# A change to a kernel

A Trainium2 kernel in raw Bass. Each change is traced through the code before it is run; then its result is given, and at the end why.

## The inputs

The reference program's inputs, by name, type and shape:

~~~text
x: float32 [8, 512, 512]
ctx_768: float32 [8, 77, 384]
L0_xattn_Wq: float32 [512, 512]
L0_xattn_Wk: float32 [384, 512]
L0_xattn_Wv: float32 [384, 512]
L0_xattn_Wo: float32 [512, 512]
L0_xattn_bo: float32 [512]
L0_ffn_clip_x: float32 [1]
L0_ffn_clip_down: float32 [1]
L0_ffn_w_gate: float32 [1408, 512]
L0_ffn_w_up: float32 [1408, 512]
L0_ffn_w_down: float32 [512, 1408]
~~~

## The kernel

This version passes the check below. Parts that the changes do not touch are left out, as marked.

~~~python
import concourse.bass as bass
from concourse import mybir
from contextlib import ExitStack
class Chain:
    def __init__(self, nc, ctx):
        self.nc, self.ctx = nc, ctx
        self.sems, self.count = {}, {}
        self.queue = {k: [] for k in ("pe", "act", "dve", "pool", "sp")}
        self.seen = {k: {} for k in self.queue}
    def add(self, engine, fn, waits=(), sig=None, by=1):
        need = []
        for tok in waits:
            if tok is None:
                continue
            name, value = tok
            if self.seen[engine].get(name, 0) < value:
                self.seen[engine][name] = value
                need.append((self.sems[name], value))
        sem = None
        if sig is not None:
            if sig not in self.sems:
                self.sems[sig] = self.ctx.enter_context(self.nc.semaphore(sig))
                self.count[sig] = 0
            sem = self.sems[sig]
            self.count[sig] += by
        self.queue[engine].append((need, fn, sem, by))
        return (sig, self.count[sig]) if sig is not None else None
    def dma(self, engine, out, in_, waits, sig):
        f32, f32r = mybir.dt.float32, mybir.dt.float32r
        out, in_ = (v.bitcast(f32) if v.dtype == f32r else v for v in (out, in_))
        return self.add(engine, lambda e: e.dma_start(out, in_), waits, sig, 16)
    def dma_turn(self, out, in_, waits, sig):
        return self.add("sp", lambda e: e.dma_start_transpose(out, in_), waits, sig, 16)
    def dma_add(self, out, in_, waits, sig):
        return self.add("pool", lambda e: e.dma_start(out, in_, accum_op=mybir.AluOpType.add), waits, sig, 16)
    def run(self, engine, e):
        for need, fn, sem, by in self.queue[engine]:
            for s, v in need:
                e.wait_ge(s, v)
            ins = fn(e)
            if sem is not None:
                ins.then_inc(sem, by)
class Tokens(dict):
    def get(self, key):
        return None if isinstance(key, int) and key < 0 else self[key]
def block_kernel(nc, x, xT, ctxT, Wq, Wk, Wv, Wo, bo, clip_x, clip_h, w_gate, w_up, w_down, out):
    f32, f32r, bf16 = mybir.dt.float32, mybir.dt.float32r, mybir.dt.bfloat16
    ALU, ACT, AX = mybir.AluOpType, mybir.ActivationFunctionType, mybir.AxisListType
    NB, L, H, D, I = 8, 77, 8, 512, 1408
    NT, NI = 32, 11
    HL = H * L
    MAGIC = 12582912.0
    EPS = 1e-5
    DEPTH = 6
    ctx = ExitStack()
    with ctx:
        c = Chain(nc, ctx)
        add, dma = c.add, c.dma
        def sb(stack, name, shape, dt=f32):
            return stack.enter_context(nc.sbuf_tensor(name, shape, dt))
        def dram(name, shape, dt):
            return nc.dram_tensor(name, shape, dt, kind="Internal").ap()
        vd = dram("v_halves", (NB * L, 2, D), f32)
        out_v = out.rearrange("(t p) d -> t p d", p=128)
        n2d = dram("n2_rows", (NT, 128, D), f32)
        wgud = dram("wgu_ints", (2 * I, D), bf16)
        wdd = dram("wd_ints", (D, I), bf16)
        hd = dram("h_spill", (2, 128, NI * 512), f32)
        identF = sb(ctx, "identF", [128, 128])
        identB = sb(ctx, "identB", [128, 128], bf16)
        ones = sb(ctx, "ones", [128, 128])
        bob = sb(ctx, "bob", [128, D])
        sdb = sb(ctx, "sdb", [128, D])
        r8 = sb(ctx, "r8", [128, NT])
        va = sb(ctx, "va", [128, NT])
        vb = sb(ctx, "vb", [128, NT])
        r2 = sb(ctx, "r2", [128, NT])
        mr2 = sb(ctx, "mr2", [128, NT])
        mhalf = sb(ctx, "mhalf", [128, 1])
        magic = sb(ctx, "magic", [128, 1])
        amx = sb(ctx, "amx", [128, NT])
        hmx = sb(ctx, "hmx", [128, NB * NI])
        mv1 = sb(ctx, "mv1", [128, NT, 2])
        mv2 = sb(ctx, "mv2", [128, NT, 2])
        bn1 = sb(ctx, "bn1", [128, 2, 6])
        bn2 = sb(ctx, "bn2", [128, 2, 6])
        wmx = sb(ctx, "wmx", [128, 26])
        wsc = sb(ctx, "wsc", [128, 26])
        wiv = sb(ctx, "wiv", [128, 26])
        fsc = sb(ctx, "fsc", [128, 22])
        mx8 = sb(ctx, "mx8", [128, 2, H])
        sm8 = sb(ctx, "sm8", [128, 2, H])
        rs8 = sb(ctx, "rs8", [128, 2, H])
        clips = sb(ctx, "clips", [128, 2])
        sge = sb(ctx, "sge", [128, 2])
        sgp = sb(ctx, "sgp", [128, 2])
        sg = sb(ctx, "sg", [128, 2])
        warm = sb(ctx, "warm", [1, 2])
        gcol = sb(ctx, "gcol", [128, 2])
        gtop = sb(ctx, "gtop", [128, 2])
        g2 = sb(ctx, "g2", [128, 2, 2])
        early = ExitStack()
        wqs = sb(early, "wqs", [128, 2, 4, D], f32r)
        xTr = sb(early, "xTr", [128, 4, 512])
        xTs = sb(early, "xTs", [128, 2, 4, 512], f32r)
        XR = 9
        xn = sb(early, "xn", [128, XR, D])
        wos = sb(early, "wos", [128, 2, 4, D], f32r)
        kst = sb(early, "kst", [128, NB, 4, 2 * L])
        setup = ExitStack()
        wkr = sb(setup, "wkr", [128, 3, D])
        ctr = sb(setup, "ctr", [128, 3, NB * L])
        wqr = sb(setup, "wqr", [128, 4, D])
        wks = sb(setup, "wks", [128, 2, 3, D], f32r)
        wor = sb(setup, "wor", [128, 4, D])
        wvr = sb(setup, "wvr", [128, 3, D])
        sb(setup, "unused", [128, 776])
        vst = sb(setup, "vst", [128, 2, 2, D], f32r)
        wvs = sb(setup, "wvs", [128, 2, 3, D], f32r)
        cts = sb(setup, "cts", [128, 2, 3, NB * L], f32r)
        setup.close()
        late = ExitStack()
        UR = 3
        RR = 4
        P = sb(late, "P", [128, UR, HL])
        PN = sb(late, "PN", [128, 2, 640])
        qs = sb(late, "qs", [128, 2, 4, 512])
# ... lines 128 to 138 left out
        tail = ExitStack()
        wgu = sb(tail, "wgu", [128, 4 * 2 * I], bf16)
        n2b = sb(tail, "n2b", [128, 2, 4, D])
        qb = sb(tail, "qb", [128, 4, D], bf16)
        nT = sb(tail, "nT", [128, 2, 4, 4, 128], bf16)
        SR = 3
        sil = sb(tail, "sil", [128, SR, 512])
        wd = sb(tail, "wd", [128, NI, D], bf16)
        h = sb(tail, "h", [128, DEPTH, NI, 512])
        tail.close()
        QO = ctx.enter_context(nc.psum_tensor("QO", [128, 1024], f32))
        SP = ctx.enter_context(nc.psum_tensor("SP", [128, 1024], f32))
        PTP = ctx.enter_context(nc.psum_tensor("PTP", [128, 1024], f32))
        WOP = ctx.enter_context(nc.psum_tensor("WOP", [128, 512], f32))
        MI = ctx.enter_context(nc.psum_tensor("MI", [128, 512], f32))
        state = {"use": 0, "banks": [QO[:, 0:512], QO[:, 512:1024]], "free": [(), ()]}
        def three(ps, pairs):
            def fn(e):
                n = len(pairs)
                for i, (lh, ll, rh, rl) in enumerate(pairs):
                    e.matmul(ps, lh, rh, start=(i == 0), stop=False)
                    e.matmul(ps, lh, rl, start=False, stop=False)
                    m = e.matmul(ps, ll, rh, start=False, stop=(i == n - 1))
                return m
            return fn
        def qo_bank(pairs_of, width, rows, waits):
            at = state["use"] % len(state["banks"])
            state["use"] += 1
            bank = state["banks"][at][0:rows, 0:width]
            return at, bank, add("pe", three(bank, pairs_of), [*state["free"][at], *waits], "qo_mm")
        def qo_product(pairs_of, width, rows, waits, outs, out_waits):
            at, bank, t = qo_bank(pairs_of, width, rows, waits)
            for k, (view, hi, lo) in enumerate(outs(bank)):
                th = add("act", lambda e, a=hi, b=view: e.activation(a, b, ACT.Copy), [t, *out_waits],
                         "qo_hi")
                tl = add("dve", lambda e, a=lo, b=view, h_=hi: e.tensor_tensor(
                    a, b, h_.bitcast(f32), ALU.subtract), [th, *out_waits], "qo_lo")
                last = (th, tl)
            state["free"][at] = (last[1],)
            return last
        def copy(engine, dst, src, waits, sig):
            if engine == "act":
                return add("act", lambda e: e.activation(dst, src, ACT.Copy), waits, sig)
            return add(engine, lambda e: e.tensor_copy(dst, src), waits, sig)
        def less(engine, dst, a, b, waits, sig):
            return add(engine, lambda e: e.tensor_tensor(dst, a, b.bitcast(f32), ALU.subtract), waits, sig)
# ... lines 185 to 188 left out
        def load_k(k):
            dma("sp", ctr[:, k, :], ctx_v[k], [], f"ld_k{k}")
            t_lk[k] = dma("act", wkr[:, k, :], wk_v[k], [], f"ld_k{k}")
# ... lines 192 to 197 left out
        def load_xT(b, waits):
            return dma("sp", xTr[:, :, :], xT_v[:, :, b * 512:(b + 1) * 512], waits, "ld_xT")
# ... lines 200 to 203 left out
        def load_xn(n, waits):
            t_xn[n] = dma("sp", xn[:, n % XR, :], x_v[n], waits, f"ld_xn{n % XR}")
# ... lines 206 to 224 left out
        def split_k(k):
            t_ch[k] = copy("act", cts[:, 0, k, :], ctr[:, k, :], [t_lk[k]], "sp_hi")
            t_kh[k] = copy("act", wks[:, 0, k, :], wkr[:, k, :], [t_lk[k]], "sp_hi")
            t_cl[k] = less("dve", cts[:, 1, k, :], ctr[:, k, :], cts[:, 0, k, :], [t_ch[k]], "sp_lo")
            t_kw[k] = less("dve", wks[:, 1, k, :], wkr[:, k, :], wks[:, 0, k, :], [t_kh[k]], "sp_lo")
        k_banks = [QO[:, 0:512], QO[:, 512:1024], SP[:, 0:512], SP[:, 512:1024], PTP[:, 0:512],
                   PTP[:, 512:1024], MI[:, :], WOP[:, :]]
        def k_mm(m, k, which, waits):
            half, j = m // 4, m % 4
            s = slice(half * 308, half * 308 + 308)
            w = slice(j * 128, j * 128 + 128)
            def fn(e):
                for i in which:
                    r = e.matmul(k_banks[m][:, 0:308], wks[:, int(i == 1), k, w], cts[:, int(i == 2), k, s],
                                 start=(k == 0 and i == 0), stop=(k == 2 and i == 1))
                return r
            return add("pe", fn, waits, "qo_mm")
        def warm_up(e):
            for _ in range(12):
                m = e.matmul(WOP[:, 0:128], ones[:, :], ones[:, :], start=True, stop=True)
            return m
        add("pe", warm_up, [t_ones])
        split_k(0)
        wsum = [vst[:, 0, i, :].bitcast(f32) for i in range(2)]
# ... lines 249 to 253 left out
        for i, waits in ((0, [t_ch[0], t_kh[0]]), (2, [t_cl[0]]), (1, [t_kw[0]])):
            for m in range(7):
                k_mm(m, 0, (i,), waits)
        t_cs = add("pe", lambda e: e.matmul(WOP[:, :], ones[:, :], wsum[0], start=True, stop=True),
                   [t_ones, t_s1], "wq_sum")
        split_k(1)
# ... lines 260 to 263 left out
        def centre(k):
            t_wqc[k] = add("dve", lambda e: e.scalar_tensor_tensor(
                out=wqr[:, k, :], in0=WOP[:, :], scalar=-1.0 / D, in1=wqr[:, k, :],
                op0=ALU.mult, op1=ALU.add), [t_cs], "wq_c")
        def split_wq(k, engine):
            t_wqh[k] = copy("act", wqs[:, 0, k, :], wqr[:, k, :], [t_wqc[k]], "sp_hi")
            if engine is not None:
                t_wql[k] = less(engine, wqs[:, 1, k, :], wqr[:, k, :], wqs[:, 0, k, :], [t_wqh[k]],
                                "wq_lo_" + engine)
        def first_xT(k):
            t_xh0[k] = copy("act", xTs[:, 0, k, :], xTr[:, k, :], [t_xT[0]], "xT_hi")
        def first_lo(k):
            t_xl[k] = less("dve", xTs[:, 1, k, :], xTr[:, k, :], xTs[:, 0, k, :], [t_xh0[k]], "xT_lo_dve")
        t_kl = {}
        def k_out(m):
            half, j = m // 4, m % 4
            b4 = slice(4 * half, 4 * half + 4)
            for g, engine in enumerate(("act", "act" if m == 0 else "dve")):
                t_kl[m, g] = copy(engine, kst[64 * g:64 * g + 64, b4, j, L * g:L * g + L],
                                  k_banks[m][64 * g:64 * g + 64, 0:308].rearrange("p (b l) -> p b l", b=4),
                                  [t_km[m], t_kz], "K_" + engine)
# ... lines 285 to 313 left out
        def v_rows(r):
            m = min(128, NB * L - r * 128)
            w = slice(r * 128, r * 128 + m)
            pairs = [(cts[:, 0, k, w], cts[:, 1, k, w], wvs[:, 0, k, :], wvs[:, 1, k, :])
                     for k in range(3)]
            last = qo_product(pairs, 512, m, [t_wvl, t_ctxl], lambda bank: [
                (bank, vst[0:m, r % 2, 0, :], vst[0:m, r % 2, 1, :])], [t_v.get(r - 2)])
            t_v[r] = dma("sp", vd[r * 128:r * 128 + m], vst[0:m, r % 2], list(last), f"st_v{r % 2}")
# ... lines 322 to 327 left out
        def split_hi(b, k):
            t_xhs[b, k] = copy("act", xTs[:, 0, k, :], xTr[:, k, :], [t_xT[b], t_qh[b - 1, 3]], "xT_hi")
        def split_lo(b, k, engine="pool"):
            t = less(engine, xTs[:, 1, k, :], xTr[:, k, :], xTs[:, 0, k, :], [t_xhs[b, k]],
                     "xT_lo_" + engine)
            t_xTs[b] = [u for u in (t_xTs[b] if b in t_xTs else []) if u[0] != t[0]] + [t]
        def q_chunk(b, m):
            w = slice(m * 128, m * 128 + 128)
            pairs = [(wqs[:, 0, k, w], wqs[:, 1, k, w], xTs[:, 0, k, :], xTs[:, 1, k, :])
                     for k in range(4)]
            if (b, m) == (0, 0):
                at, bank = 0, state["banks"][0]
                state["use"] = 1
                for k in range(4):
                    def fn(e, k=k):
                        e.matmul(bank, pairs[k][0], pairs[k][2], start=(k == 0), stop=False)
                        e.matmul(bank, pairs[k][0], pairs[k][3], start=False, stop=False)
                        return e.matmul(bank, pairs[k][1], pairs[k][2], start=False, stop=(k == 3))
                    t_qh[b, m] = add("pe", fn, [*state["free"][0], t_wql[k], t_xl[k]], "qo_mm")
            else:
                at, bank, t_qh[b, m] = qo_bank(pairs, 512, 128, [t_wql[2], t_wql[3], *t_xTs[b]])
            t_q[b] = copy("act", qs[:, b % 2, m, :], bank,
                          [t_qh[b, m], t_S.get(4 * (b - 2) + 3), t_ctxl, t_wql[2], t_wql[3]], "q_out")
            state["free"][at] = (t_q[b],)
        M0 = 64
        M1 = L - M0
        def load_vb(b):
            waits = [t_v[(b * L + L - 1) // 128], t_v[b * L // 128], t_PV.get(b - 1), t_vb["zero"]]
            for half in range(2):
                c0 = half * 64
                for part in range(2):
                    dma("sp", vbd[c0:c0 + M0, part, 0:4, c0:c0 + 64],
# ... lines 360 to 366 left out
        def S_bank(n):
            return QO if n == 30 else SP
        def S(n):
            b, t = n // 4, n % 4
            w = slice(t * 128, t * 128 + 128)
            if n == 30:
                free = [t_oss[6, 0], t_oss[6, 1]]
            else:
                free = [t_sub[29] if n == 31 else t_sub.get(n - 1)]
            if t == 1 and b > 0:
                free += [t_oss[b - 1, 2], t_oss[b - 1, 3]]
            def fn(e):
                for j in range(4):
                    o = S_bank(n)[:, (j // 2) * 512 + (j % 2) * 154:(j // 2) * 512 + (j % 2) * 154 + 154]
                    m = e.matmul(o, qs[:, b % 2, j, w], kst[:, b, j, :], start=(j % 2 == 0), stop=True,
                                 skip_group_check=True)
                return m
            t_S[n] = add("pe", fn, [t_q[b], *t_kl, *free], "S_mm")
        def S4(n):
            return S_bank(n)[:, :].rearrange("p (a c) -> p a c", a=2)[:, :, 0:308].rearrange(
                "p a (h l) -> p a h l", h=4)
        t_mx, t_ag1, t_sum, t_rec = [Tokens() for _ in range(4)]
        def soft_max(n):
            mx = mx8[:, n % 2, :].rearrange("p (a h) -> p a h", a=2)
            t_mx[n] = add("dve", lambda e: e.reduce_max(mx, S4(n), AX.X), [t_S[n], t_sub.get(n - 2)],
                          "sm_max")
        def soft_sub(n):
            u = P[:, n % UR, 0:HL].rearrange("p (a h l) -> p a h l", a=2, h=4)
            mb = mx8[:, n % 2, :].rearrange("p (a h) -> p a h", a=2).unsqueeze(3).broadcast_to(
                [128, 2, 4, L])
            t_sub[n] = add("dve", lambda e: e.tensor_tensor(u, S4(n), mb, ALU.subtract),
                           [t_mx[n], t_norm.get(n - UR), t_wkl, t_ctxl], "sm_sub")
        def soft_exp(n):
            t_exp[n] = add("act", lambda e: e.activation(P[:, n % UR, 0:HL], P[:, n % UR, 0:HL], ACT.Exp,
                                                         scale=r8[:, n:n + 1]),
                           [t_sub[n], t_r8[n]], "sm_exp")
        def soft_sum(n):
            u = P[:, n % UR, 0:HL].rearrange("p (h l) -> p h l", h=H)
            t_sum[n] = add("dve", lambda e: e.reduce_sum(sm8[:, n % 2, :], u, AX.X), [t_exp[n]], "sm_sum")
        def soft_rec(n):
            t_rec[n] = add("dve", lambda e: e.reciprocal(rs8[:, n % 2, :], sm8[:, n % 2, :]),
                           [t_sum[n], t_norm.get(n - 2)], "sm_rec")
        def soft_norm(n):
            u = P[:, n % UR, 0:HL].rearrange("p (h l) -> p h l", h=H)
            for at, l0, l1, pitch in ((0, 0, M0, 64), (512, M0, L, 16)):
                to = PN[:, n % 2, at:at + H * pitch].rearrange("p (h l) -> p h l", h=H)[:, :, 0:l1 - l0]
                rb = rs8[:, n % 2, :].unsqueeze(2).broadcast_to([128, H, l1 - l0])
                t_norm[n] = add("pool", lambda e, to=to, rb=rb, l0=l0, l1=l1: e.tensor_tensor(
                    to, u[:, :, l0:l1], rb, ALU.mult), [t_rec[n], t_PT.get(n - 2), t_pz], "sm_nrm")
        def PT_bank(n):
            return QO if n == 30 else PTP
        def PT(n):
            free = t_sub[30] if n == 30 else t_pl[29] if n == 31 else t_pl.get(n - 1)
            def fn(e):
                for k in range(5):
                    m = e.transpose(PT_bank(n)[:, k * 128:k * 128 + 128], PN[:, n % 2, k * 128:k * 128 + 128],
                                    identF[:, :])
                return m
            t_PT[n] = add("pe", fn, [t_norm[n], free, t_pz, t_idF, *t_kl], "PT")
        def PT_src(n):
            return PT_bank(n)[:, 0:640].rearrange("p (k c) -> p k c", k=5)
        def PT_high(n):
            b, t = n // 4, n % 4
            w = slice(t * 128, t * 128 + 128)
            t_ph[n] = copy("act", pts[:, 0, :, w], PT_src(n), [t_PT[n], t_PV.get(b - 1), t_wol, t_wvl], "PT_hi")
        def PT_low(n):
            w = slice(n % 4 * 128, n % 4 * 128 + 128)
            t_pl[n] = less("dve", pts[:, 1, :, w], PT_src(n), pts[:, 0, :, w], [t_ph[n]], "PT_lo")
        pv_at = {}
        def PV_rest(b):
            banks = []
            for j in range(2):
                at = state["use"] % 2
                state["use"] += 1
                banks.append((at, state["banks"][at], state["free"][at]))
            for k in range(2):
                banks.append((None, SP[:, 512 * k:512 * k + 512], (t_sub[min(4 * b + 4, NT - 1)],)))
            pv_at[b] = banks
            def fn(e):
                for i, (hv, hp) in enumerate(((0, 0), (0, 1), (1, 0))):
                    for j in range(4):
                        q = slice(32 * j, 32 * j + 32)
                        m = e.matmul(banks[j][1], vbd[q, hv, 4, :], pts[q, hp, 4, :], start=(i == 0), stop=False)
                return m
            add("pe", fn, [t_pl[4 * b + 3], t_vb[b], *(t for bank in banks for t in bank[2])], "qo_mm")
        def PV(b, j):
            at, bank, _ = pv_at[b][j]
            def fn(e):
                e.matmul(bank, vbd[:, 0, j, :], pts[:, 0, j, :], start=False, stop=False)
                e.matmul(bank, vbd[:, 0, j, :], pts[:, 1, j, :], start=False, stop=False)
                return e.matmul(bank, vbd[:, 1, j, :], pts[:, 0, j, :], start=False, stop=True)
            t_PV[b] = add("pe", fn, [], "qo_mm")
            hi, lo = os_[:, 0, j, :], os_[:, 1, j, :]
            waits = [t_Wo.get(4 * b - 1)] + t_flat
# ... lines 461 to 463 left out
            if j < 2:
                state["free"][at] = (t_oss[b, j],)
        def wo_bank(n):
            return {30: PTP[:, 0:512], 31: SP[:, 0:512]}.get(n, (WOP, MI)[n % 2][:, :])
        def wo(n):
            b, t = n // 4, n % 4
            w = slice(t * 128, t * 128 + 128)
            free = {30: t_pl[31], 31: t_oss[7, 2]}[n] if n >= 30 else t_x1.get(n - 2)
            for j in range(4):
                def fn(e, j=j):
                    e.matmul(wo_bank(n), os_[:, 0, j, w], wos[:, 0, j, :], start=(j == 0), stop=False)
                    e.matmul(wo_bank(n), os_[:, 0, j, w], wos[:, 1, j, :], start=False, stop=False)
                    return e.matmul(wo_bank(n), os_[:, 1, j, w], wos[:, 0, j, :], start=False,
                                    stop=(j == 3))
                t_Wo[n] = add("pe", fn, [t_oss[b, j] if b == 7 else t_oss[b, 1], t_wol, free, t_c], "Wo_mm")
        def first_stats(n):
            t_bn1[n] = add("dve", lambda e: e.bn_stats(out=bn1[:, n % 2, :], in_=xn[:, n % XR, :]),
                           [t_xn[n]], "st1")
        def first_aggr(n):
            t_ag1[n] = add("dve", lambda e: e.bn_aggr(out=mv1[:, n, :], in_=bn1[:, n % 2, :]),
                           [t_bn1[n]], "ag1")
        def first_scale(n):
            t1 = add("pool", lambda e: e.tensor_scalar(va[:, n:n + 1], mv1[:, n, 1:2], EPS, 64.0,
                                                       ALU.add, ALU.mult), [t_ag1[n]], "va")
            t_r8[n] = add("pool", lambda e: e.tensor_tensor(r8[:, n:n + 1], va[:, n:n + 1], mhalf[:, :],
                                                            ALU.pow), [t1, t_mh], "r8")
        def first_bias(n):
            t_xb[n] = add("pool", lambda e: e.tensor_tensor(xn[:, n % XR, :], xn[:, n % XR, :],
                                                            bob[:, :], ALU.add), [t_bn1[n], t_bo], "xb")
        def residual(n, engine="dve"):
            k = n % RR
            t_x1[n] = add(engine, lambda e: e.tensor_tensor(x1[:, k, :], wo_bank(n), xn[:, n % XR, :],
                                                           ALU.add),
                          [t_Wo[n], t_xb[n], t_x1s.get(n - RR), t_n2.get(n - RR)] + t_flat, "x1" if engine == "dve" else "x1_p")
            t_x1s[n] = dma("sp", out_v[n], x1[:, k, :], [t_x1[n]], f"st_x1_{k}")
        def second_stats(n):
            t_st2[n] = add("dve", lambda e: e.bn_stats(out=bn2[:, n % 2, :], in_=x1[:, n % RR, :]),
                           [t_x1[n]], "st2")
        def second_aggr(n):
            t_mv2[n] = add("dve", lambda e: e.bn_aggr(out=mv2[:, n, :], in_=bn2[:, n % 2, :]), [t_st2[n]],
                           "ag2")
        def second_scale(n):
            t1 = add("pool", lambda e: e.tensor_scalar(vb[:, n:n + 1], mv2[:, n, 1:2], EPS, 1.0,
                                                       ALU.add, ALU.mult), [t_mv2[n]], "vb")
            t2 = add("pool", lambda e: e.tensor_tensor(r2[:, n:n + 1], vb[:, n:n + 1], mhalf[:, :],
                                                       ALU.pow), [t1, t_mh], "r2")
            t_r2[n] = add("pool", lambda e: e.tensor_scalar(mr2[:, n:n + 1], mv2[:, n, 0:1],
                                                            r2[:, n:n + 1], -1.0, ALU.mult, ALU.mult),
                          [t2], "mr2")
        def normed(n):
            k = n % RR
            t_n2[n] = add("act", lambda e: e.activation(n2[:, k, :], x1[:, k, :], ACT.Identity,
                                                        bias=mr2[:, n:n + 1], scale=r2[:, n:n + 1]),
                          [t_r2[n], t_n2s.get(n - RR), t_am.get(n - RR)], "n2")
            t_n2s[n] = dma("sp", n2d[n], n2[:, k, :], [t_n2[n]], f"st_n2_{k}")
        def largest(n):
            t_am[n] = add("dve", lambda e: e.tensor_reduce(amx[:, n:n + 1], n2[:, n % RR, :], AX.X,
                                                           ALU.max, apply_absolute_value=True),
                          [t_n2[n]], "amx")
        def last_normed(n):
            k = n % RR
            t_n2[n] = add("dve", lambda e: e.tensor_scalar(n2[:, k, :], x1[:, k, :], mv2[:, n, 0:1], r2[:, n:n + 1],
                                                           ALU.subtract, ALU.mult),
                          [t_r2[n], t_n2s[n - RR], t_am[n - RR]], "n2_d")
            t_n2s[n] = dma("sp", n2d[n], n2[:, k, :], [t_n2[n]], f"st_n2_{k}")
# ... lines 529 to 532 left out
        W_ORDER = [*range(22)]
        for at, tile in ((4, 22), (8, 23), (12, 24), (16, 25)):
            W_ORDER.insert(at, tile)
        def w_row(i):
            i = W_ORDER[i]
            return (wg_v[i], 4) if i < 11 else (wu_v[i - 11], 4) if i < 22 else (wd_v[i - 22], NI)
        def w_load(i):
            src, n = w_row(i)
            t_wr[i] = dma("sp", wraw[:, i % 2, 0:n * 128], src, [t_wb.get(i - 2), t_wol, t_wvl],
                          f"ld_w{i % 2}")
        def w_top(i):
            v = wraw[:, i % 2, 0:w_row(i)[1] * 128]
            t_wmx[i] = add("dve", lambda e: e.tensor_reduce(wmx[:, i:i + 1], v, AX.X, ALU.max,
                                                            apply_absolute_value=True), [t_wr[i]], "w_mx")
        def w_scale(i):
            at = W_ORDER[i]
            t_wsc[i] = add("dve", lambda e: e.tensor_scalar_mul(wsc[:, at:at + 1], wmx[:, i:i + 1],
                                                                1.0 / 127.0), [t_wmx[i]], "w_sc")
        def w_inverse(i):
            t_wiv[i] = add("dve", lambda e: e.reciprocal(
                wiv[:, i:i + 1], wsc[:, W_ORDER[i]:W_ORDER[i] + 1]), [t_wsc[i]],
                           "w_iv")
        def w_round(i):
            n = w_row(i)[1]
            v = wraw[:, i % 2, 0:n * 128]
            t_wy[i] = add("act", lambda e: e.activation(v, v, ACT.Identity, bias=magic[:, :],
                                                        scale=wiv[:, i:i + 1]), [t_wiv[i], t_mg], "w_y")
        def w_integer(i):
            n = w_row(i)[1]
            v = wraw[:, i % 2, 0:n * 128]
            t_wb[i] = add("pool", lambda e: e.tensor_scalar(wint[:, i % 2, 0:n * 128], v, -MAGIC, 1.0, ALU.add,
                                                            ALU.mult), [t_wy[i], t_ws.get(i - 2)], "w_int")
            r = W_ORDER[i]
            out_ = wgud[r * 128:r * 128 + 128, :] if r < 22 else wdd[(r - 22) * 128:(r - 21) * 128, :]
            t_ws[i] = dma("sp", out_, wint[:, i % 2, 0:n * 128], [t_wb[i]], f"st_w{i % 2}")
        for k in range(3):
# ... lines 569 to 602 left out
        for n in range(4, XR):
            load_xn(n, [])
        t_sge = add("act", lambda e: e.activation(sge[:, :], clips[:, :], ACT.Exp, scale=-1.0),
                    [t_clip], "sg_e")
        t_sg = add("dve", lambda e: e.tensor_scalar_add(sgp[:, :], sge[:, :], 1.0), [t_sge], "sg_p")
        t_sg = add("dve", lambda e: e.reciprocal(sg[:, :], sgp[:, :]), [t_sg], "sg")
        DEFER = (1, 2)
        def attend(s):
# ... lines 611 to 613 left out
            def when(key, fn, *args):
                if on[key]:
                    fn(*args)
            def x_in():
                if s + 4 >= XR and s + 4 < NT:
                    load_xn(s + 4, [t_x1.get(s + 4 - XR)])
            def turned():
                PT(s)
                PT_high(s)
            if s < 26 and s != 2:
                w_load(s)
            if t == 0 and b + 2 < NB:
                t_xT[b + 2] = load_xT(b + 2, t_xTs[b + 1])
            late_low = s - 1 >= 0 and (s - 1) % 4 in DEFER
            if t == 0:
# ... lines 629 to 648 left out
                if s > 0:
                    S(s + 1)
                    soft_max(s + 1)
                    soft_sub(s + 1)
                if 1 <= b < NB:
                    load_vb(b)
                PT_high(s)
# ... lines 656 to 661 left out
            elif t < 3:
                if t == 1 and b + 1 < NB and s != 1:
                    q_chunk(b + 1, t)
                when("s", S, s + 1)
# ... lines 666 to 675 left out
                when("w", w_inverse, s - 1)
                if b + 1 < NB:
                    if t == 2 or s == 1:
                        q_chunk(b + 1, t)
# ... lines 680 to 699 left out
                when("wo", second_stats, s - 5)
                if t == 2 and 1 <= b and b + 2 < NB:
                    for k in range(4):
                        split_hi(b + 2, k)
# ... lines 704 to 708 left out
                if t not in DEFER:
                    PT_low(s)
            else:
                when("s", S, s + 1)
                when("s", soft_max, s + 1)
                if s > 3:
                    PT_low(s - 1)
                else:
                    v_rows(4)
                    PT(s)
# ... lines 719 to 722 left out
                when("s", soft_exp, s + 1)
                if s > 3 and b + 2 < NB:
                    split_lo(b + 2, 3, "dve")
                when("wo", wo, s - 5)
# ... lines 727 to 752 left out
            when("s", soft_norm, s + 1)
            more = t == 2 and b + 2 < NB
            if more:
                for k in range(2 if s == 2 else 3):
                    split_lo(b + 2, k)
                when("w", w_integer, s - 1)
            else:
                when("w", w_integer, s - 1)
                if t != 0:
# ... lines 762 to 764 left out
            if more:
                when("wo", second_scale, s - 5)
                when("x", first_scale, s + 3)
                when("x", first_bias, s + 3)
            if t == 3 and 1 <= b and b + 2 < NB:
                q_chunk(b + 2, 0)
            if s == 0:
# ... lines 772 to 775 left out
        def load_n2(b, waits):
            for tt in range(4):
                t_nl[b, tt] = dma("sp", n2b[:, b % 2, tt, :], n2d[4 * b + tt], waits, f"ld_n2b{b % 2}{tt}")
        def load_wgu(k):
            c.dma_turn(wgu[:, :].rearrange("p (k n) -> p k n", k=4)[:, k, :], wgud[:, k * 128:k * 128 + 128],
                     [t_qh[7, 3], t_ws[24], t_ws[25]], "ld_wgu")
        def last_batch():
            def second(n):
                second_stats(n)
                second_aggr(n)
                second_scale(n)
# ... lines 787 to 857 left out
        for s in range(28):
# ... lines 859 to 861 left out
            if s == 3:
                t_flat = [t_v[4], t_v[3], t_wol, ("qo_mm", c.count["qo_mm"])]
            if s == 27:
                load_wgu(0)
                load_wgu(1)
        last_batch()
        t_wgu = ("ld_wgu", c.count["ld_wgu"])
        gone = [t_S[31], t_q[7]]
        for r in range(4):
            dgt = wraw[:, 0, r * 128:r * 128 + 128]
            t_dg = add("act", lambda e, r=r, dgt=dgt: e.activation(dgt, identF[:, :], ACT.Identity,
                                                                   scale=wsc[:, 22 + r:23 + r]),
                       [t_idF, t_wsc[25], t_wb[24], t_wb[25]], "dg")
        for n in range(28, NT):
            wo(n)
            normed(n - 1)
            residual(n)
            second_stats(n)
            second_aggr(n)
            second_scale(n)
            for at in {28: (24, 25), 29: (26, 27), 30: (28,), 31: (29, 30)}[n]:
                largest(at)
            if n == 30:
                load_n2(0, gone + [t_n2s[tt] for tt in range(4)])
        add("act", lambda e: e.activation(warm[:, :], sge[0:1, :], ACT.Silu), [t_sge], "warm")
        last_normed(31)
        largest(31)
        load_n2(1, gone + [t_n2s[4 + tt] for tt in range(4)])
        def spread_scale(e):
            for r in range(4):
                m = e.matmul(QO[:, 512 + r * 128:640 + r * 128], ones[:, :], wraw[:, 0, r * 128:r * 128 + 128],
                             start=True, stop=True)
            return m
        t = add("pe", spread_scale, [t_dg, t_oss[7, 1]], "sd_mm")
        t_sdb = copy("act", sdb[:, :], QO[:, 512:1024], [t], "sdb")
        def keep_clock(n):
            def fn(e):
                for _ in range(n):
                    m = e.matmul(WOP[:, 0:128], ones[:, :], ones[:, :], start=True, stop=True)
                return m
            add("pe", fn, [t_x1[30]])
        def whole_scale(which, src, diag, diag_waits, waits, ahead, behind):
            keep_clock(ahead)
            a = add("dve", lambda e: e.tensor_reduce(gcol[:, which:which + 1], src, AX.X, ALU.max), waits,
                    "g_col")
            a = add("dve", lambda e: e.tensor_scalar_mul(diag, identF[:, :], gcol[:, which:which + 1]),
                    [a, *diag_waits], "g_dg")
            a = add("pe", lambda e: e.matmul(MI[:, 0:128], ones[:, :], diag, start=True, stop=True),
                    [a], "g_mm")
            keep_clock(behind)
            a = add("dve", lambda e: e.reduce_max(gtop[:, which:which + 1], MI[:, 0:128], AX.X), [a],
                    "g_top")
            a = add("dve", lambda e: e.tensor_scalar(g2[:, which, 0:1], gtop[:, which:which + 1],
                                                     sg[:, which:which + 1], 1.0 / 127.0, ALU.mult,
                                                     ALU.mult), [a, t_sg], "g_out")
            return add("dve", lambda e: e.reciprocal(g2[:, which, 1:2], g2[:, which, 0:1]), [a], "g_out")
        t_g1 = whole_scale(0, amx[:, :], wraw[:, 1, 0:128], [t_wb[25], t_ws[25]],
                           [("amx", c.count["amx"])], 14, 14)
        flown = [t_x1s[n] for n in range(28, 32)] + [t_n2s[n] for n in range(28, 32)]
        t_wdl = c.dma_turn(wd[:, :, :], wdd, flown + [t_g1, t_sdb, t_ws[24], t_ws[25]], "ld_wd")
        PB = PTP[:, :].bitcast(bf16)
        t_q1, t_q2, t_qt, t_nT, t_g, t_u, t_sil, t_h, t_hm = [Tokens() for _ in range(9)]
        t_qd = Tokens()
        t_xy = Tokens()
        def quant_y(b, tt):
            v = n2b[:, b % 2, tt, :]
            if b == 0 and tt == 0:
                t_xy[4 * b + tt] = add("dve", lambda e: e.tensor_scalar(
                    v, v, g2[:, 0, 1:2], MAGIC, ALU.mult, ALU.add), [t_nl[b, tt], t_g1], "x_y0")
            else:
                t_xy[4 * b + tt] = add("act", lambda e: e.activation(
                    v, v, ACT.Identity, bias=magic[:, :], scale=g2[:, 0, 1:2]), [t_nl[b, tt], t_g1], "x_y")
        def quant_top(b, tt):
            n = 4 * b + tt
            t_q1[n] = add("dve", lambda e: e.tensor_scalar(qb[:, tt, :], n2b[:, b % 2, tt, :], -MAGIC,
                                                           127.0, ALU.add, ALU.min),
                          [t_xy[n], t_qt.get(n - 4), t_g1], "x_q")
        def quant_low(b, tt):
            n = 4 * b + tt
            t_qd[n] = add("dve", lambda e: e.tensor_scalar_max(qb[:, tt, :], qb[:, tt, :], -128.0),
                          [t_q1[n]], "x_q2")
        def turn(b, tt, engine="act"):
            n = 4 * b + tt
            def fn(e):
                for k in range(4):
                    m = e.transpose(PB[:, (n % 2) * 1024 + k * 128:(n % 2) * 1024 + k * 128 + 128],
                                    qb[:, tt, k * 128:k * 128 + 128], identB[:, :])
                return m
            t_qt[n] = add("pe", fn, [t_qd[n], t_nT.get(n - 2)], "x_tr")
            t_nT[n] = copy(engine, nT[:, b % 2, tt, :, :],
                           PB[:, (n % 2) * 1024:(n % 2) * 1024 + 512].rearrange("p (k c) -> p k c", k=4),
                           [t_qt[n], t_u.get((b - 2) * NI + NI - 1), t_g1],
                           "x_T_" + engine)
        def turn_group(b):
            t = c.dma_turn(nT[:, b % 2].rearrange("p t k c -> p (t k) c"), qb[:, :, :].rearrange("p t d -> p (t d)"),
                           [t_qd[4 * b + 3], t_u.get((b - 2) * NI + NI - 1)], "x_turn")
            for tt in range(4):
                t_qt[4 * b + tt] = t_nT[4 * b + tt] = t
        def ffn(b, ic):
            n = b * NI + ic
            wv_ = wgu[:, :].rearrange("p (k n) -> p k n", k=4)
            gp = QO[:, (n % 2) * 512:(n % 2) * 512 + 512]
            up = SP[:, (n % 2) * 512:(n % 2) * 512 + 512]
            def prod(ps, col):
                def fn(e):
                    for k in range(4):
                        m = e.matmul(ps, wv_[:, k, col:col + 128], nT[:, b % 2, :, k, :], start=(k == 0),
                                     stop=(k == 3))
                    return m
                return fn
            if n > 1:
                t_g[n] = add("pe", prod(gp, ic * 128), [t_nT[4 * b + 2], t_nT[4 * b + 3], t_sil[n - 2]], "g_mm1")
                t_u[n] = add("pe", prod(up, I + ic * 128), [t_h[n - 2]], "u_mm")
            t_sil[n] = add("act", lambda e: e.activation(sil[:, n % SR, :], gp, ACT.Silu,
                                                         scale=fsc[:, ic:ic + 1]),
                           [t_g[n], t_fs, t_h.get(n - SR)], "silu")
            hv = h[:, b % DEPTH, ic, :]
            t_h[n] = add("dve", lambda e: e.scalar_tensor_tensor(
                out=hv, in0=up, scalar=fsc[:, 11 + ic:12 + ic], in1=sil[:, n % SR, :], op0=ALU.mult,
                op1=ALU.mult), [t_u[n], t_sil[n], t_sp.get(b - DEPTH)] + (flown if b == 4 else []), "h")
            t_hm[n] = add("dve", lambda e: e.tensor_reduce(hmx[:, n:n + 1], hv, AX.X, ALU.max,
                                                           apply_absolute_value=True), [t_h[n]], "hmx")
        def first_rows(tt):
            wv_ = wgu[:, :].rearrange("p (k n) -> p k n", k=4)
            w = slice(tt * 128, tt * 128 + 128)
            for ic in range(2):
                for bank, col, into in ((QO, ic * 128, t_g), (SP, I + ic * 128, t_u)):
                    def fn(e, bank=bank, col=col, ic=ic):
                        for k in range(4):
                            m = e.matmul(bank[:, ic * 512:ic * 512 + 512][:, w], wv_[:, k, col:col + 128],
                                         nT[:, 0, tt, k, :], start=(k == 0), stop=(k == 3))
                        return m
                    into[ic] = add("pe", fn, [t_nT[tt], t_wgu, t_sdb], "g_mm1" if into is t_g else "u_mm")
        t_sp = Tokens()
        for tt in (0, 1, 2):
            quant_y(0, tt)
        for tt in (0, 1, 2):
            quant_top(0, tt)
            quant_low(0, tt)
        turn(0, 0, "act")
        turn(0, 1, "dve")
        first_rows(0)
        quant_y(0, 3)
        turn(0, 2, "act")
        first_rows(1)
        quant_top(0, 3)
        quant_low(0, 3)
        turn(0, 3, "dve")
        t_fs = add("dve", lambda e: e.tensor_scalar_mul(fsc[:, :], wsc[:, 0:22], g2[:, 0, 0:1]),
                   [t_g1], "fsc")
        first_rows(2)
        first_rows(3)
        for b in range(NB):
            for ic in range(NI):
                ffn(b, ic)
                if b + 1 < NB and ic in (0, 2, 4, 6):
                    quant_y(b + 1, ic // 2)
                    quant_top(b + 1, ic // 2)
                    quant_low(b + 1, ic // 2)
                if b + 1 < NB and ic == 6:
                    turn_group(b + 1)
            if b + 2 < NB:
                load_n2(b + 2, [t_q1[4 * b + 3]] + [t_n2s[4 * (b + 2) + tt] for tt in range(4)])
            if b < 2:
                t_sp[b] = dma("sp", hd[b], h[:, b, :, :].rearrange("p k n -> p (k n)"),
                              [t_h[b * NI + NI - 1]], f"st_h{b}")
        t_g2 = whole_scale(1, hmx[:, :], bob[:, 0:128], [t_am[31]], [("hmx", c.count["hmx"])], 8, 14)
        hq = wgu[:, :].rearrange("p (r k n) -> p r k n", r=2, k=NI)
        xo = n2b[:, :, :, :].rearrange("p a t n -> p (a t) n")
        order = [2, 3, 4, 5, 6, 7, 0, 1]
        where = {b: b % DEPTH for b in range(2, 8)}
        where[0], where[1] = 2, 3
        t_back, t_hy, t_hq, t_dn, t_om, t_oa, t_xl1, t_os = [Tokens() for _ in range(8)]
        LAST = (30, 31)
        def load_x1(m):
            n = 4 * order[m // 4] + m % 4
            t_xl1[m] = dma("sp", xo[:, 6 + m - LAST[0], :], out_v[n], [t_x1s[n], t_q1[31]], f"ld_x1b{m}")
        for m in LAST:
            load_x1(m)
        parts_of, done, halfway = {}, {}, []
        def quant_h(i, p):
            b = order[i]
            k0, k1 = parts_of[i][p]
            hv = h[:, where[b], k0:k1, :]
            qv = hq[:, i % 2, k0:k1, :]
            if i == 0 and p == 0:
                a = add("dve", lambda e: e.tensor_scalar(hv, hv, g2[:, 1, 1:2], MAGIC, ALU.mult, ALU.add),
                        [t_g2], "h_y0")
            else:
                a = add("act", lambda e: e.activation(hv, hv, ACT.Identity, bias=magic[:, :],
                                                      scale=g2[:, 1, 1:2]),
                        [t_g2] + ([t_back[b, p]] if b < 2 else []), "h_y")
            a = add("dve", lambda e: e.tensor_scalar(qv, hv, -MAGIC, 127.0, ALU.add, ALU.min),
                    [a, t_dn.get(4 * (i - 2) + 3)], "h_q")
            finish_h()
            halfway.append((i, p, qv, a))
        def finish_h():
            if halfway:
                i, p, qv, a = halfway.pop()
                done[i, p] = add("dve", lambda e: e.tensor_scalar_max(qv, qv, -128.0), [a], "h_q2")
        def load_h(i, p):
            k0, k1 = parts_of[NB - 1][p]
            t_back[i, p] = dma("sp", h[:, where[i], k0:k1, :].rearrange("p k n -> p (k n)"),
                               hd[i][:, k0 * 512:k1 * 512], [done[i, len(parts_of[i]) - 1], t_sp[i]],
                               f"ld_h{i}{p}")
        down_bank = [QO[:, 0:512], QO[:, 512:1024], SP[:, 0:512], SP[:, 512:1024], PTP[:, 0:512],
                     PTP[:, 512:1024], WOP[:, :], MI[:, :]]
        def down_part(i, tt, p):
            m = 4 * i + tt
            ps = down_bank[m % 8]
            k0, k1 = parts_of[i][p]
            def fn(e):
                for k in range(k0, k1):
                    mm = e.matmul(ps, hq[:, i % 2, k, tt * 128:tt * 128 + 128], wd[:, k, :],
                                  start=(k == 0), stop=(k == NI - 1))
                return mm
            t_dn[m] = add("pe", fn, [done[i, p], t_wdl, t_om.get(m - 8), t_g2], "dn_mm")
        def down_out(i, tt):
            m = 4 * i + tt
            n = 4 * order[i] + tt
            ps = down_bank[m % 8]
            t_dn[m] = ("dn_mm", c.count["dn_mm"]) if i else t_dn[m]
            so = m % 6
            t_om[m] = add("dve", lambda e: e.tensor_tensor(xo[:, so, :], ps, sdb[:, :], ALU.mult),
                          [t_dn[m], t_sds, t_os.get(m - 6), t_q1[31]], "o_m")
            if m in LAST:
                t_oa[m] = add("dve", lambda e: e.tensor_tensor(xo[:, so, :], xo[:, so, :], xo[:, 6 + m - LAST[0], :],
                                                               ALU.add), [t_om[m], t_xl1[m]], "o_a")
                t_os[m] = dma("sp", out_v[n], xo[:, so, :], [t_oa[m]], f"st_p{m % 6}")
            else:
                t_os[m] = c.dma_add(out_v[n], xo[:, so, :], [t_om[m], t_x1s[n]], f"st_o{m % 6}")
        for i in range(NB):
            parts_of[i] = [(k, k + 1) for k in range(NI)] if i == 0 else [(0, 3), (3, 6), (6, 9),
                                                                                  (9, 11)]
        for p in range(NI):
            quant_h(0, p)
            if p == 0:
                t_sds = add("dve", lambda e: e.tensor_scalar_mul(sdb[:, :], sdb[:, :], g2[:, 1, 0:1]),
                            [t_g2, t_sdb], "sds")
        quant_h(1, 0)
        for p in range(NI):
            for tt in range(4):
                down_part(0, tt, p)
        quant_h(1, 1)
        for i in range(NB):
            for tt in range(4):
                if i + 1 < NB and (i > 0 or tt < 2):
                    quant_h(i + 1, tt if i else tt + 2)
                    if (i, tt) == (0, 1) or (i > 0 and tt == 3):
                        finish_h()
# ... lines 1112 to 1115 left out
                if 1 <= i <= 4 and tt % 2 == 1:
                    load_h((i - 1) // 2, 2 * ((i - 1) % 2) + tt // 2)
        every = [(k, v) for k, v in c.count.items() if k.startswith("st_")]
        c.add("sp", lambda e: None, every)
        block = ctx.enter_context(nc.Block())
        @block.sync
        def _(e):
            c.run("sp", e)
        @block.gpsimd
        def _(e):
            c.run("pool", e)
        @block.scalar
        def _(e):
            c.run("act", e)
        @block.vector
        def _(e):
            c.run("dve", e)
        @block.tensor
        def _(e):
            c.run("pe", e)
def kernel(**inputs):
    import numpy as np
# ... lines 1138 to 1141 left out
    ctx = np.ascontiguousarray(inputs["ctx_768"]).reshape(616, 384)
# ... lines 1143 to 1151 left out
    args = [nc.dram_tensor(k, a.shape, mb.dt.from_np(a.dtype), kind="ExternalInput").ap()
            for k, a in arrays.items()]
    args.append(nc.dram_tensor("out_0", (4096, 512), mb.dt.float32, kind="ExternalOutput").ap())
# ... lines 1155 to 1158 left out
~~~

## The check

Each version is built for the chip and then run in the instruction-level simulator with its race detector on. The run must end, and the outputs must be finite and agree with the reference within bounds. A version can fail by a data race, a semaphore race, a deadlock, NaN or inf, wrong values, a read of memory that it has not written, or a refusal by the build. The simulator fills memory that was never written with NaN and refuses most reads of bytes that still belong to an earlier tile.

## Change 1, to the kernel above

~~~diff
--- before.py
+++ after.py
@@ -79,7 +79,7 @@
         mhalf = sb(ctx, "mhalf", [128, 1])
         magic = sb(ctx, "magic", [128, 1])
         amx = sb(ctx, "amx", [128, NT])
-        hmx = sb(ctx, "hmx", [128, NB * NI])
+        hmx = sb(ctx, "hmx", [128, NB * NI + 1])
         mv1 = sb(ctx, "mv1", [128, NT, 2])
         mv2 = sb(ctx, "mv2", [128, NT, 2])
         bn1 = sb(ctx, "bn1", [128, 2, 6])
@@ -916,7 +916,7 @@
                                                      ALU.mult), [a, t_sg], "g_out")
             return add("dve", lambda e: e.reciprocal(g2[:, which, 1:2], g2[:, which, 0:1]), [a], "g_out")
         t_g1 = whole_scale(0, amx[:, :], wraw[:, 1, 0:128], [t_wb[25], t_ws[25]],
-                           [("amx", c.count["amx"])], 14, 14)
+                           [("amx", c.count["amx"])], 20, 14)
         flown = [t_x1s[n] for n in range(28, 32)] + [t_n2s[n] for n in range(28, 32)]
         t_wdl = c.dma_turn(wd[:, :, :], wdd, flown + [t_g1, t_sdb, t_ws[24], t_ws[25]], "ld_wd")
         PB = PTP[:, :].bitcast(bf16)
@@ -981,6 +981,30 @@
                 op1=ALU.mult), [t_u[n], t_sil[n], t_sp.get(b - DEPTH)] + (flown if b == 4 else []), "h")
             t_hm[n] = add("dve", lambda e: e.tensor_reduce(hmx[:, n:n + 1], hv, AX.X, ALU.max,
                                                            apply_absolute_value=True), [t_h[n]], "hmx")
+        def last_chunk():
+            n, b, ic = NB * NI - 1, NB - 1, NI - 1
+            wv_ = wgu[:, :].rearrange("p (k n) -> p k n", k=4)
+            for half in range(2):
+                w = slice(half * 256, half * 256 + 256)
+                gp = QO[:, (n % 2) * 512:(n % 2) * 512 + 512][:, w]
+                up = SP[:, (n % 2) * 512:(n % 2) * 512 + 512][:, w]
+                for ps, col, into in ((gp, ic * 128, t_g), (up, I + ic * 128, t_u)):
+                    def fn(e, ps=ps, col=col, half=half):
+                        for k in range(4):
+                            m = e.matmul(ps, wv_[:, k, col:col + 128], nT[:, b % 2, 2 * half:2 * half + 2, k, :],
+                                         start=(k == 0), stop=(k == 3))
+                        return m
+                    into[n] = add("pe", fn, [t_nT[4 * b + 3], t_sil[n - 2], t_h[n - 2]],
+                                  "g_mm1" if into is t_g else "u_mm")
+                sv = sil[:, n % SR, w]
+                t_sil[n] = add("act", lambda e, sv=sv, gp=gp: e.activation(sv, gp, ACT.Silu, scale=fsc[:, ic:ic + 1]),
+                               [t_g[n], t_h[n - SR]], "silu")
+                hv = h[:, b % DEPTH, ic, w]
+                t_h[n] = add("dve", lambda e, hv=hv, up=up, sv=sv: e.scalar_tensor_tensor(
+                    out=hv, in0=up, scalar=fsc[:, 11 + ic:12 + ic], in1=sv, op0=ALU.mult, op1=ALU.mult),
+                             [t_u[n], t_sil[n], t_sp[b - DEPTH]], "h")
+                t_hm[n] = add("dve", lambda e, hv=hv, at=n + half: e.tensor_reduce(
+                    hmx[:, at:at + 1], hv, AX.X, ALU.max, apply_absolute_value=True), [t_h[n]], "hmx")
         def first_rows(tt):
             wv_ = wgu[:, :].rearrange("p (k n) -> p k n", k=4)
             w = slice(tt * 128, tt * 128 + 128)
@@ -1013,6 +1037,9 @@
         first_rows(3)
         for b in range(NB):
             for ic in range(NI):
+                if (b, ic) == (NB - 1, NI - 1):
+                    last_chunk()
+                    continue
                 ffn(b, ic)
                 if b + 1 < NB and ic in (0, 2, 4, 6):
                     quant_y(b + 1, ic // 2)
~~~

### Trace

1. The hunks, in order.
- `hmx` grows from 88 to 89 fp32 columns.
- The first `whole_scale` call gets `ahead` = 20 in place of 14: more matmuls into `WOP[:, 0:128]`, no semaphore.
- New `last_chunk`: two halves of 256 columns; touches QO and SP columns, `wgu`, `nT`, `sil`, `h`, `hmx`, `fsc`; semaphores `g_mm1`, `u_mm`, `silu`, `h`, `hmx`.
- The main loop calls `last_chunk()` in place of `ffn(7, 10)`.

2. `hmx`. Columns 0 to 86 are written by `ffn` for n = 0 to 86. `last_chunk` writes `at = n + half`, that is 87 and 88. The read `whole_scale(1, hmx[:, :], ...)` waits on `("hmx", c.count["hmx"])`, evaluated after the loop, now 87 + 2 = 89. All 89 columns are written before that read. `hmx` itself grows by 4 bytes per partition; the whole SBUF layout cannot be summed, since lines 128 to 138 are left out. All stacks start after `hmx`, so they move together.

3. `keep_clock(20)`. The matmuls read `ones` and write `WOP[:, 0:128]` after `[t_x1[30]]`. `wo_bank(28)` is WOP, read by `residual(28)`; `t_x1[30]` is a later count of `x1` on the vector engine, so that read is covered. Six more matmuls sit behind the same wait. Closed by `add("pe", fn, [t_x1[30]])`.

4. The skipped tail of the loop body. At b = 7, `b + 1 < NB` is false, so `continue` drops no `quant_y` or `turn_group` call. The statements after the inner loop need `b + 2 < NB` or `b < 2`, also false. The removed `ffn(7, 10)` carried: `t_nT[30]`, `t_nT[31]`, `t_sil[85]` on the gate product; `t_h[85]` on the up product; `t_g`, `t_fs`, `t_h[84]` on silu; `t_u`, `t_sil`, `t_sp[1]` on h. `t_nT[30]` equals `t_nT[31]`, because `turn_group(7)` gives all four the same token. `t_fs` is dropped from the silu, but `seen["act"]` already holds it from `ffn(0, 0)`, so the original emitted no such wait at n = 87 either.

5. Numbers in `last_chunk`. n = 87, b = 7, ic = 10, n % 2 = 1, n % SR = 0, b % DEPTH = 1, b % 2 = 1. `gp` is QO columns 512 to 767 for half 0 and 768 to 1023 for half 1. QO is 1024 fp32 wide, two 2 KiB banks, so both halves lie in QO's second bank. Likewise both `up` halves lie in SP's second bank. All outputs span 128 partitions.

6. Operands and shapes. The moving operand `nT[:, 1, 2*half:2*half+2, k, :]` is 2 × 128 = 256 bf16 columns, matching `ps` of 256 fp32. The stationary operand is `wv_[:, k, 1280:1408]` for the gate and `2688:2816` for up; 2 × I = 2816, in bounds. `sv`, `gp`, `up`, `hv` are all 256 wide. The `scalar_tensor_tensor` takes one PSUM tensor input, `up`, and one SBUF input. `ps`, `col`, `half`, `sv`, `gp`, `hv`, `up`, `at` are bound as defaults; `ic`, `b`, `wv_` never change. Each closure therefore sees the right values.

7. Half 0 waits. Counts before the call: `silu` = 87, `h` = 87 (n = 0 to 86, token of n is n + 1). The gate product waits `t_nT[31]`, `t_sil[85]` = (`silu`, 86) and `t_h[85]` = (`h`, 86). These are the last readers of QO's and SP's second banks (n = 85, odd). `ffn(7, 9)`, n = 86, waited only on n = 84, so both waits are emitted here. The silu writes `sil[:, 0, 0:256]` after `t_h[84]`, the last reader of slot 0, and becomes (`silu`, 88). The h product waits on `t_u[87]`, (`silu`, 88) and `t_sp[1]`, the spill of `h[:, 1]`, and becomes (`h`, 88). Half 0 is ordered.

8. Half 1 waits. The list is the same: `[t_nT[4 * b + 3], t_sil[n - 2], t_h[n - 2]]`. `seen["pe"]` already holds those values, so no wait is emitted. The tensor queue runs gate half 0, up half 0, gate half 1, up half 1 back to back. Is anything ordering gate half 1, a write into QO columns 768 to 1023, against the half-0 silu, which reads QO columns 512 to 767 in the same bank? Of the tensor engine's counts, the silu waits only for gate half 0's `g_mm1` increment. The tensor engine does not wait on (`silu`, 88) anywhere in `last_chunk`. The silu can start when gate half 0 completes; the tensor engine then runs four matmuls for up half 0 and goes straight into gate half 1. A 256-column activation from PSUM overlaps that window closely. The Trainium skill's page "PSUM — Partial Sum Buffer" states that two engines on one bank and quadrant at once collide even at disjoint columns, that the hardware raises `PSUM_COLLISION` and readers get wrong data, and that PSUM must be guarded by bank rather than by address. The two accesses are unordered on one bank across all four quadrants.

9. The same question on SP. The half-0 `scalar_tensor_tensor` reads SP columns 512 to 767 after `t_u[87]` of half 0 and (`silu`, 88). Up half 1 writes SP columns 768 to 1023 with no wait on (`h`, 88). No chain links them in either direction: of the tensor engine's counts, the vector read waits on the half-0 `u_mm` count only. A second unordered pair on one bank.

10. Written-bits. Gate half 1 opens with `start=True`, which by the same page clears the bits of the whole bank but not the data. Gate half 0's group has ended earlier on the tensor queue, and matmuls complete in program order, so no accumulation is cut; half 0's data stays readable. This gives no wrong sums by itself.

11. Half 1 downstream. `t_g[87]` and `t_u[87]` are overwritten with the half-1 tokens before the half-1 silu and h are added, so silu (`silu`, 89) and h (`h`, 89) wait on the right products. `sil[:, 0, 256:512]` and `h[:, 1, 10, 256:512]` are disjoint from half 0's SBUF ranges. Each reduce waits on its own `t_h[n]`.

12. Later users. `down_part` writes the QO and SP banks after `t_g2`, which descends from (`hmx`, 89), which follows (`h`, 89), which follows (`silu`, 89) and the half-1 `u_mm`. `quant_h` overwrites `wgu` and `h` after `t_g2` too. Every wait names an increment that is queued earlier in program order, so no cycle forms. Each semaphore of `last_chunk` keeps a single incrementing engine.

13. Weighing. Values, indices, bounds and deadlock close. What remains is steps 8 and 9: tensor-engine writes of half 1 into the bank that the scalar and vector engines read for half 0, with no semaphore between them. The lack of ordering holds on every schedule; the bytes are disjoint, so it shows only as a bank conflict, and how finely the race detector resolves banks is something the Trainium skill does not say. The first pair met is gate half 1 against the half-0 silu on QO's second bank. The forecast is a data race of the PSUM bank conflict kind.

Verdict before the run: it fails with a data race (chance of passing: 14 in 100).

### Result

The version failed with a data race.

~~~text
PsumBankConflict: PSUM bank conflict (core 0): Activation READ(QO) and the earlier PE WRITE(QO) both use PSUM bank 1, partitions 0-31, and nothing orders them: the earlier instruction is PE instruction #2189 and engine Activation is only synchronized with PE instructions through #2181.
Prior Instruction I-6912 :  PE Matmult out=[dt.float32@QO_set+768:[[1024, 128], [1, 256]]] in=[dt.bfloat16@nT_set+3456:[[4096, 128], [512, 2], [1, 128]], dt.bfloat16@wgu_set+9728:[[11264, 128], [1, 128]]] start_tensor_calc=False stop_tensor_calc=True tile_size=(128, 128) tile_position=(0, 0)  update:S[g_mm1]++1
Current Instruction I-2220 : ACT Activation wait:S[h]>=85 out=[dt.float32@sil_set:[[1536, 128], [1, 256]]] in=[dt.float32@QO_set+512:[[1024, 128], [1, 256]], 0, dt.float32@fsc_set+10:[[22, 128], [1, 1]], 0] func=ActivationFunctionType.Silu  update:S[silu]++1
~~~

## Trying a fix

Step 8 found this. PE #2189 (I-6912) is the last gate matmul of half 1, at `QO_set+768`; the Activation is half 0's silu at `QO_set+512`, synchronized through #2181. Step 9's SP pair is the same slip. Half 1 needs separate banks; PTP's two are idle.

~~~diff
--- before.py
+++ after.py
@@ -987,6 +987,6 @@
             for half in range(2):
                 w = slice(half * 256, half * 256 + 256)
-                gp = QO[:, (n % 2) * 512:(n % 2) * 512 + 512][:, w]
-                up = SP[:, (n % 2) * 512:(n % 2) * 512 + 512][:, w]
+                gp = (PTP[:, 0:512] if half else QO[:, (n % 2) * 512:(n % 2) * 512 + 512])[:, w]
+                up = (PTP[:, 512:1024] if half else SP[:, (n % 2) * 512:(n % 2) * 512 + 512])[:, w]
                 for ps, col, into in ((gp, ic * 128, t_g), (up, I + ic * 128, t_u)):
                     def fn(e, ps=ps, col=col, half=half):
~~~

Half 1 writes PTP while half 0 is read from QO and SP, so neither pair shares a bank. PTP's last readers are the copies of `turn(0, 0)` to `turn(0, 3)`, and the tensor engine already waited for them in `first_rows`. `down_part` reaches PTP only after `t_g2`, which follows both halves. Counts and space stay as they were. The remaining risk is a second fault hidden by the first, perhaps tied to a left-out line. Chance of passing: 90 in 100.

The patched version passed the check.

The run confirms that the race is gone and that the check finds no second fault behind it; the patched version was not run on a chip. The patch cures the fault: the four products now use four banks, with no wait added. It gives up no part of the change. No run tested the raised `ahead` or the SP move alone.

## Why change 1 failed

The deciding rule comes from the Trainium skill's page "PSUM — Partial Sum Buffer": two engines on one bank and quadrant collide even at disjoint columns. If the two accesses overlap, a chip raises `PSUM_COLLISION` and the reader can get wrong data.

`ffn` was safe: one product per bank, banks alternating by `n % 2`, and reuse behind `t_sil[n - 2]` and `t_h[n - 2]`.

The trace in hindsight. Step 8 decided it, with step 5's bank arithmetic: it named gate half 1 against the half-0 silu, the pair in the message.

The message settles step 13's doubt: the detector works by bank and quadrant, with disjoint columns counting. The run stopped before it reported step 9's SP pair, which the patched version no longer has. Step 2's space check rested on left-out lines, and the build accepted the kernel. Step 8's "overlaps that window closely" was a timing guess that the verdict did not need.

To carry over. When a matmul output is split by columns so that another engine reads the first part early, map each part to its 2 KiB PSUM bank. Parts that share a bank and a 32-partition quadrant need separate banks or quadrants, or an order, in either direction, between the later matmul and the earlier part's reader.
